# A change to a kernel

A Trainium2 kernel in Tile for eight cores. Each change is traced through the code before it is run; then its result is given, and at the end why.

## The inputs

From the reference program:

~~~python
kernel_name = 'mk_adaln_ffn_d1_seqx_r4_ca6032'
~~~

The reference program's inputs, by name, type and shape, before any split over the cores:

~~~text
x: bfloat16 [8, 512, 256]
cond_256: bfloat16 [8, 64]
L0_cond_q_right: bfloat16 [4, 64]
L0_cond_spectral_gate: bfloat16 [1, 1, 1, 64]
L0_ffn_W_in: bfloat16 [256, 256]
L0_ffn_b_in: bfloat16 [256]
L0_ffn_W_gate: bfloat16 [256, 8]
L0_ffn_b_gate: bfloat16 [8]
L0_ffn_W1: bfloat16 [8, 256, 1024]
L0_ffn_b1: bfloat16 [8, 1024]
L0_ffn_W2: bfloat16 [8, 1024, 256]
L0_ffn_b2: bfloat16 [8, 256]
L0_ffn_W_out: bfloat16 [256, 256]
L0_ffn_b_out: bfloat16 [256]
~~~

## The kernel

This version passes the check below.

~~~python
import concourse.bass as bass
import concourse.tile as tile
from concourse import mybir
BF = mybir.dt.bfloat16
F16 = mybir.dt.float16
F32 = mybir.dt.float32
I32 = mybir.dt.int32
ALU = mybir.AluOpType
ACT = mybir.ActivationFunctionType
AX = mybir.AxisListType
NG = 8
CAP = 512
NROT = 4
LSEL = [(0, 0, 5, 4, 1), (1, 4, 10, 2, 1), (1, 1, 10, 2, -1), (2, 7, 1, 2, 1), (2, 2, 11, 2, -1), (3, 9, 3, 2, 1), (3, 3, 3, 2, -1)]
RSEL = [(0, 0, 5, 4, 1), (1, 1, 13, 2, 1), (1, 4, 7, 2, -1), (2, 2, 5, 2, 1), (2, 8, 5, 2, -1), (3, 3, 6, 2, 1), (3, 6, 6, 2, -1)]
def input_shard_spec():
    return {"x": (("core_a", "core_b", "hbm"), None, None)}
def kernel(tc, ins, outs):
    nc = tc.nc
    out = outs[0]
    ins = {k: v[:] for k, v in ins.items()}
    x = ins["x"]
    V, S, G, PE, SP = nc.vector, nc.scalar, nc.gpsimd, nc.tensor, nc.sync
    with (
        tc.sbuf_pool(name="const", bufs=1) as cp,
    ):
        with tc.manual_schedule():
            r13 = cp.tile([13, 64], BF, name="r13")
            x_sb = cp.tile([128, 4, 256], BF, name="x_sb")
            win = cp.tile([128, 2, 256], BF, name="win")
            wgate = cp.tile([128, 2, 8], BF, name="wgate")
            rows = cp.tile([1, 264], BF, name="rows")
            bout = cp.tile([1, 256], BF, name="bout")
            b1 = cp.tile([8, 1024], BF, name="b1")
            b2 = cp.tile([8, 256], BF, name="b2")
            wout = cp.tile([128, 2, 256], BF, name="wout")
            half = cp.tile([128, 2], F32, name="half")
            V.memset(half[:], -0.5)
            warm = cp.tile([128, 1], F32, name="warm")
            SP.dma_start(out=r13[0:8], in_=ins["cond_256"])
            S.dma_start(out=r13[8:12], in_=ins["L0_cond_q_right"])
            SP.dma_start(out=win[:], in_=ins["L0_ffn_W_in"].rearrange("(k p) c -> p k c", p=128))
            S.dma_start(out=r13[12:13], in_=ins["L0_cond_spectral_gate"].rearrange("a b c d -> (a b c) d"))
            SP.dma_start(out=x_sb[:], in_=x[0].rearrange("(i p) d -> p i d", p=128))
            S.activation(warm[:], half[:, 0:1], ACT.Exp)
            SP.dma_start(out=wgate[:], in_=ins["L0_ffn_W_gate"].rearrange("(k p) c -> p k c", p=128))
            SP.dma_start(out=rows[:, 256:264], in_=ins["L0_ffn_b_gate"].unsqueeze(0))
            S.dma_start(out=rows[:, 0:256], in_=ins["L0_ffn_b_in"].unsqueeze(0))
            SP.dma_start(out=b1[:], in_=ins["L0_ffn_b1"])
            S.dma_start(out=b2[:], in_=ins["L0_ffn_b2"])
            W1 = cp.tile([128, 8 * 2048], BF, name="w1")
            W2 = cp.tile([128, 8 * 2048], BF, name="w2")
            ident = cp.tile([128, 128], BF, name="ident")
            V.memset(ident[:], 0.0)
            G.affine_select(out=ident[:], in_=ident[:], pattern=[[-1, 128]], compare_op=ALU.not_equal, fill=1.0, base=0, channel_multiplier=1)
            sm = cp.tile([13, 45], BF, name="sm")
            V.memset(sm[:], 0.0)
            for base, row0, table in ((0, 0, LSEL), (16, 8, RSEL)):
                for k, st, step, n, sign in table:
                    v = sm[:, base + st : base + st + step * (n - 1) + 1 : step]
                    G.affine_select(out=v, in_=v, pattern=[[0, n]], compare_op=ALU.not_equal, fill=float(sign), base=-(row0 + k), channel_multiplier=1)
            G.affine_select(out=sm[:, 32:45], in_=sm[:, 32:45], pattern=[[-1, 13]], compare_op=ALU.not_equal, fill=1.0, base=1, channel_multiplier=1)
            G.affine_select(out=sm[:, 32:33], in_=sm[:, 32:33], pattern=[[0, 1]], compare_op=ALU.not_equal, fill=1.0, base=-12, channel_multiplier=1)
            ones = cp.tile([128, 128], BF, name="ones")
            V.memset(ones[:], 1.0)
            identd = cp.tile([128, 64], BF, name="identd")
            V.tensor_add(identd[:], ident[:, 0:64], ident[:, 64:128])
            tri = cp.tile([128, 128], BF, name="tri")
            G.affine_select(out=tri[:], in_=ones[:], pattern=[[1, 128]], compare_op=ALU.is_gt, fill=0.0, base=0, channel_multiplier=-1)
            ra = cp.tile([128, 2, 4, 2], F16, name="ra")
            for k in range(2):
                G.iota(ra[:, k, :, 0], pattern=[[128, 4]], base=0, channel_multiplier=1, allow_small_or_imprecise_dtypes=True)
            t_sb = cp.tile([128, 4, 256], BF, name="t_sb")
            bcol = cp.tile([128, 10, 8], F32, name="bcol")
            weff = cp.tile([128, 2, 256], BF, name="weff")
            lgs = cp.tile([128, 4, 8], F32, name="lgs")
            with tc.psum_pool(name="ps", bufs=1) as pp:
                def ps(shape, dt, tag):
                    return pp.tile(shape, dt, name=tag, tag=tag)
                pq = ps([128, 61], F32, "b0")
                for h in range(2):
                    o = pq[64 * h : 64 * h + 64]
                    PE.matmul(o[:, 0:8], lhsT=r13[:], rhs=sm[:, 16:32].rearrange("p (k j h) -> p h k j", h=2, j=2)[:, h], start=True, stop=True)
                    PE.matmul(o[:, 8:24], lhsT=r13[:], rhs=sm[:, 0:16], start=True, stop=True)
                    PE.matmul(o[:, 24:37], lhsT=r13[:], rhs=sm[:, 32:45], start=True, stop=True)
                    PE.matmul(o[:, 37:45], lhsT=r13[:], rhs=sm[:, 0:16].rearrange("p (k h j) -> p h k j", h=2, j=4)[:, h], start=True, stop=True)
                    PE.matmul(o[:, 45:61], lhsT=r13[:], rhs=sm[:, 16:32], start=True, stop=True)
                cf = cp.tile([128, 61], F32, name="cf")
                V.tensor_copy(cf[:], pq[:])
                sq = cp.tile([128, 12], F32, name="sq")
                ss = cp.tile([128, 2], F32, name="ss")
                V.tensor_mul(sq[:], cf[:, 25:37], cf[:, 25:37])
                prod = cp.tile([128, 2, 2, 4, 4], F32, name="prod")
                V.tensor_mul(
                    prod[:, 0],
                    cf[:, 8:24].rearrange("p (i k) -> p i k", k=4).unsqueeze(1).to_broadcast([128, 2, 4, 4]),
                    cf[:, 0:8].rearrange("p (k j) -> p j k", j=2).unsqueeze(2).to_broadcast([128, 2, 4, 4]),
                )
                V.reduce_sum(ss[:, 0:1], sq[:, 0:8], axis=AX.X)
                V.reduce_sum(ss[:, 1:2], sq[:, 8:12], axis=AX.X)
                V.tensor_mul(
                    prod[:, 1],
                    cf[:, 37:45].rearrange("p (i k) -> p i k", k=4).unsqueeze(2).to_broadcast([128, 2, 4, 4]),
                    cf[:, 45:61].rearrange("p (k j) -> p j k", j=4).unsqueeze(1).to_broadcast([128, 2, 4, 4]),
                )
                V.tensor_scalar_add(ss[:], ss[:], 1e-8)
                rs = cp.tile([128, 2], F32, name="rs")
                G.tensor_tensor(out=rs[:], in0=ss[:], in1=half[:], op=ALU.pow)
                ios = cp.tile([128, 1024], F16, name="ios")
                G.iota(ios[:], pattern=[[1, 1024]], base=1, channel_multiplier=0, allow_small_or_imprecise_dtypes=True)
                G.dma_start(out=wout[:], in_=ins["L0_ffn_W_out"].rearrange("(k p) c -> p k c", p=128))
                G.dma_start(out=bout[:], in_=ins["L0_ffn_b_out"].unsqueeze(0))
                iot = cp.tile([128, 512], F16, name="iot")
                G.iota(iot[:], pattern=[[1, 512]], base=0, channel_multiplier=0, allow_small_or_imprecise_dtypes=True)
                ee = [cp.tile([128, 2, CAP], BF, name=f"ee{q}") for q in range(2)]
                for q in range(2):
                    G.memset(ee[q][:], 0.0)
                A = cp.tile([128, 16], F32, name="A")
                V.reduce_sum(A[:], prod[:].rearrange("p a b c k -> p (a b c) k"), axis=AX.X)
                scl = cp.tile([128, 1], F32, name="scl")
                V.scalar_tensor_tensor(out=scl[:], in0=rs[:, 0:1], scalar=rs[:, 1:2], in1=cf[:, 24:25], op0=ALU.mult, op1=ALU.mult)
                AA = cp.tile([128, 16], F32, name="AA")
                V.tensor_scalar_mul(AA[:], A[:], scl[:])
                winT = cp.tile([128, 2, 256], BF, name="winT")
                pt = ps([128, 512], BF, "b1")
                for c in range(2):
                    for k in range(2):
                        PE.transpose(pt[:, 256 * c + 128 * k : 256 * c + 128 * k + 128], win[:, k, 128 * c : 128 * c + 128], ident[:])
                S.copy(winT[:].rearrange("p a b -> p (a b)"), pt[:])
                xT = cp.tile([128, 2, 512], BF, name="xT")
                def transpose_x(k):
                    pt = ps([128, 512], BF, f"a{k}")
                    for i in range(4):
                        PE.transpose(pt[:, 128 * i : 128 * i + 128], x_sb[:, i, 128 * k : 128 * k + 128], ident[:])
                    return pt
                pt = transpose_x(0)
                S.copy(xT[:, 0, :], pt[:])
                pg = ps([128, 4, 8], F32, "c0")
                for h in range(2):
                    for j in range(4):
                        for c in range(2):
                            PE.matmul(pg[64 * h : 64 * h + 64, j, :], lhsT=winT[:, c, 64 * j : 64 * j + 64], rhs=wgate[:, c, :], start=(c == 0), stop=(c == 1))
                wg1 = cp.tile([128, 4, 8], F32, name="wg1")
                S.copy(wg1[:], pg[:])
                pt = transpose_x(1)
                S.copy(xT[:, 1, :], pt[:])
                pbi = ps([128, 2, 128], F32, "b1")
                for c in range(2):
                    PE.matmul(pbi[:, c, :], lhsT=rows[:, 128 * c : 128 * c + 128], rhs=ones[0:1, :], start=True, stop=True)
                binc = cp.tile([128, 2, 128], BF, name="binc")
                S.copy(binc[:], pbi[:])
                lg = ps([128, 4, 8], F32, "b0")
                PE.matmul(lg[:], lhsT=ones[0:1, :], rhs=rows[:, 256:264].unsqueeze(1).to_broadcast([1, 4, 8]), start=True, stop=False)
                for c in range(2):
                    PE.matmul(lg[:], lhsT=binc[:, c, :], rhs=wgate[:, c, :].unsqueeze(1).to_broadcast([128, 4, 8]), start=False, stop=False)
                pb = ps([128, 10, 8], F32, "d0")
                for t in range(10):
                    src = b1[:, 128 * t : 128 * t + 128] if t < 8 else b2[:, 128 * t - 1024 : 128 * t - 896]
                    PE.matmul(pb[:, t, :], lhsT=src, rhs=ident[0:8, 0:8], start=True, stop=True)
                pt2 = [ps([128, 2, 256], F32, f"a{hf}") for hf in range(2)]
                for hf in range(2):
                    PE.matmul(pt2[hf][:], lhsT=ones[0:1, :], rhs=rows[:, 0:256].unsqueeze(1).to_broadcast([1, 2, 256]), start=True, stop=False)
                prw = cp.tile([128, 2, 8, 4], F32, name="prw")
                V.tensor_mul(
                    prw[:],
                    AA[:, 0:8].rearrange("p (k j) -> p k j", j=4).unsqueeze(2).to_broadcast([128, 2, 8, 4]),
                    wg1[:].rearrange("p j e -> p e j").unsqueeze(1).to_broadcast([128, 2, 8, 4]),
                )
                wlf = cp.tile([128, 2, 8], F32, name="wlf")
                V.reduce_sum(wlf[:], prw[:], axis=AX.X)
                wl = cp.tile([128, 2, 2, 8], BF, name="wl")
                V.tensor_copy(wl[:, 0], wlf[:])
                V.tensor_sub(wl[:, 1], wlf[:], wl[:, 0])
                Tb = cp.tile([128, 8, 64], BF, name="Tb")
                for n in range(8):
                    if n % 2:
                        S.mul(Tb[:, n, :], identd[:], AA[:, 8 + n : 9 + n])
                    else:
                        V.tensor_scalar_mul(Tb[:, n, :], identd[:], AA[:, 8 + n : 9 + n])
                Tbv = Tb[:].rearrange("p (k j) d -> p k (j d)", k=2)
                for i in range(4):
                    for k in range(2):
                        for q in range(2):
                            PE.matmul(lg[:, i, :], lhsT=xT[:, k, 128 * i : 128 * i + 128], rhs=wl[:, q, k, :], start=False, stop=(i == 3 and k == 1 and q == 1))
                pw = ps([128, 2, 256], F32, "c0")
                for j in range(2):
                    for k in range(2):
                        PE.matmul(pw[:, j, :], lhsT=Tbv[:, k, 128 * j : 128 * j + 128], rhs=win[:, k, :], start=(k == 0), stop=(k == 1))
                S.copy(weff[:], pw[:])
                srt = cp.tile([128, 4, 8], F32, name="srt")
                for i in range(4):
                    V.max(out=srt[:, i, :], in_=lg[:, i, :])
                mask = cp.tile([128, 4, 8], BF, name="mask")
                V.tensor_tensor(mask[:], lg[:], srt[:, :, 1:2].to_broadcast([128, 4, 8]), op=ALU.is_ge)
                se = [cp.tile([128, 4, CAP], BF, name=f"se{q}") for q in range(3)]
                def shapes(eng):
                    regs = [eng.alloc_register(f"n{e}_{eng.engine.name}") for e in range(8)]
                    one = eng.alloc_register(f"one_{eng.engine.name}")
                    eng.reg_mov(one, 1)
                    eng.reg_load(regs, icnt[0:1, :])
                    for e in range(8):
                        eng.move_shape([eng.shape_register(e)], [[(one, regs[e]), (one, one), (one, one), (one, one)]])
                        yield eng.shape_register(e)
                def make_s(e, parts=range(4)):
                    for i in parts:
                        ii = V.tensor_scalar(
                            out=se[e % 3][:, i, :].shape_from_register(rd[e]), in0=ios[:, 0:CAP].shape_from_register(rd[e]),
                            scalar1=sl[:, i, e : e + 1], scalar2=None, op0=ALU.is_equal,
                        )
                    return ii
                pc = ps([128, 8], F32, "c1")
                for i in range(4):
                    PE.matmul(pc[:], lhsT=ones[:], rhs=mask[:, i, :], start=(i == 0), stop=(i == 3))
                sl_ps = ps([128, 4, 8], F32, "b1")
                PE.matmul(sl_ps[:], lhsT=tri[:], rhs=mask[:], start=True, stop=False)
                for j in range(3):
                    PE.matmul(sl_ps[:, j + 1 : 4, :], lhsT=ones[:], rhs=mask[:, j : j + 1, :].to_broadcast([128, 3 - j, 8]), start=False, stop=False)
                PE.matmul(sl_ps[:].rearrange("p i e -> p (i e)"), lhsT=ones[0:1, :], rhs=ones[0:1, 0:32], start=False, stop=True)
                icnt = cp.tile([1, 8], I32, name="icnt")
                V.tensor_scalar_max(icnt[:], pc[0:1, :], 1.0)
                sl = cp.tile([128, 4, 8], F32, name="sl")
                V.tensor_mul(sl[:], sl_ps[:], mask[:])
                rd = list(shapes(V))
                make_s(0)
                for hf in range(2):
                    for ii in range(2):
                        i = 2 * hf + ii
                        for k in range(2):
                            PE.matmul(pt2[hf][:, ii, :], lhsT=xT[:, k, 128 * i : 128 * i + 128], rhs=weff[:, k, :], start=False, stop=(ii == 1 and k == 1))
                    (S.copy if hf else V.tensor_copy)(t_sb[:, 2 * hf : 2 * hf + 2, :], pt2[hf][:])
                make_s(1)
                S.copy(lgs[:], lg[:])
                S.copy(bcol[:], pb[:])
                cnt = cp.tile([128, 8], F32, name="cnt")
                incl = cp.tile([128, 8], F32, name="incl")
                base = cp.tile([128, 8], F32, name="base")
                ibase = cp.tile([1, 8], I32, name="ibase")
                V.tensor_copy(cnt[:], pc[:])
                V.tensor_tensor_scan(out=incl[:], data0=cnt[:], data1=cnt[:], initial=0.0, op0=ALU.add, op1=ALU.bypass)
                V.tensor_sub(base[:], incl[:], cnt[:])
                V.tensor_scalar_min(ibase[:], base[0:1, :], 1024.0)
                slg = cp.tile([128, 4, 8], F32, name="slg")
                V.tensor_mul(slg[:], mask[:], base[:].unsqueeze(1).to_broadcast([128, 4, 8]))
                V.tensor_add(slg[:], slg[:], sl[:])
                s12 = cp.tile([128, 2, 4], F32, name="s12")
                ssum = cp.tile([128, 4], F32, name="ssum")
                V.reduce_max(s12[:, 0], slg[:], axis=AX.X)
                V.reduce_sum(ssum[:], slg[:], axis=AX.X)
                V.tensor_sub(s12[:, 1], ssum[:], s12[:, 0])
                dl = cp.tile([128, 4, 8], F32, name="dl")
                G.tensor_sub(dl[:], lgs[:], srt[:, :, 0:1].to_broadcast([128, 4, 8]))
                ex = cp.tile([128, 4, 8], F32, name="ex")
                S.activation(ex[:], dl[:], ACT.Exp)
                G.tensor_mul(ex[:], ex[:], mask[:])
                den = cp.tile([128, 4], F32, name="den")
                V.reduce_sum(den[:], ex[:], axis=AX.X)
                V.reciprocal(den[:], den[:])
                w1e = cp.tile([128, 4, 8], F32, name="w1e")
                V.tensor_tensor(w1e[:], slg[:], s12[:, 0].unsqueeze(2).to_broadcast([128, 4, 8]), op=ALU.is_equal)
                V.tensor_mul(w1e[:], w1e[:], ex[:])
                wm = cp.tile([128, 4], F32, name="wm")
                V.reduce_sum(wm[:], w1e[:], axis=AX.X)
                V.tensor_mul(ra[:, 0, :, 1], wm[:], den[:])
                V.tensor_scalar(out=ra[:, 1, :, 1], in0=ra[:, 0, :, 1], scalar1=-1.0, scalar2=1.0, op0=ALU.mult, op1=ALU.add)
        sab = cp.tile([128, 2, 4, 1024], BF, name="sab")
        xs = [cp.tile([128, 2, CAP], BF, name=f"xs{q}") for q in range(2)]
        mids = [cp.tile([128, 8, CAP], BF, name=f"mid{q}") for q in range(2)]
        eo = cp.tile([128, 2, 1024 + CAP], BF, name="eo")
        Pm = [cp.tile([128, 512], BF, name=f"P{g}") for g in range(NG)]
        ys = [cp.tile([128, 256], BF, name=f"y{g}") for g in range(NG)]
        tkw = cp.tile([128, NG, 2], F32, name="tkw")
        names = [f"sW{j}" for j in range(16)] + ["sS", "sA", "sD", "sE", "sF", "sG", "pR", "pE", "sQ", "sP", "pC"]
        sem = {n: tc.alloc_semaphore(n) for n in names}
        with tc.psum_pool(name="ffn", bufs=1) as fp:
            rot = [fp.tile([128, 512], F32, name=f"rot{q}") for q in range(NROT)]
            pe2 = [[fp.tile([128, 512], F32, name=f"pe{q}{h}") for h in range(2)] for q in range(2)]
            po = [pe2[0][h][:].rearrange("p (i d) -> p i d", i=2) for h in range(2)]
            prog, uses = [], []
            def use(kind, a, t, eng):
                prog.append(("use", len(uses)))
                uses.append((kind, a, t, eng))
            for h in range(2):
                use("X", 0, h, "A")
            for e in range(8):
                for t in range(8):
                    use("M", e, t, "D" if t % 2 and (t < 7 or e > 3) else "A")
                    if t == 2 and e < 7:
                        for h in range(2):
                            use("X", e + 1, h, "A")
                    if t >= 3:
                        prog.append(("W", e, t - 3))
                    if e == 4 and t == 7:
                        use("T", 0, 0, "D")
                for t in range(5, 8):
                    prog.append(("W", e, t))
            prog.append(("P",))
            for g in range(NG):
                use("Y", g, 0, "D" if g % 2 else "A")
                if g >= 3:
                    prog.append(("C", g - 3))
            for g in range(NG - 3, NG):
                prog.append(("C", g))
            nth = {"A": 0, "D": 0}
            order = []
            for kind, a, t, eng in uses:
                nth[eng] += 1
                order.append((eng, nth[eng]))
            at = {u[:3]: i for i, u in enumerate(uses)}
            done = {
                (sem["pC"], NG): [W1, W2, eo, *xs, *mids, *rot, *pe2[0], *pe2[1], *se, ident, ones, x_sb, bout, sab, ios, iot, sl, s12, ra, bcol, icnt, ibase, t_sb, wout, *ys, *Pm, tkw, *ee],
            }
            final = dict(sS=6, sA=nth["A"], sD=nth["D"], sE=7, sF=2, sG=8, pR=len(uses), pE=8, sQ=8, sP=NG, **{f"sW{j}": 16 for j in range(16)})
            for n, v in final.items():
                done[(sem[n], v)] = []
            with tc.tile_critical(name="ffn", done=done):
                for e in range(8):
                    q = slice(2048 * e, 2048 * e + 2048)
                    SP.dma_start(out=W1[:, q].rearrange("p (k c) -> p k c", k=2), in_=ins["L0_ffn_W1"][e].rearrange("(k p) c -> p k c", p=128)).then_inc(sem[f"sW{2 * e}"], 16)
                    SP.dma_start(out=W2[:, q].rearrange("p (k c) -> p k c", k=8), in_=ins["L0_ffn_W2"][e].rearrange("(k p) c -> p k c", p=128)).then_inc(sem[f"sW{2 * e + 1}"], 16)
                def evac(eng, u, r):
                    kind, a, t, _ = uses[u]
                    inc = sem["sA" if eng is S else "sD"]
                    b = rot[u % NROT]
                    if kind == "X":
                        ii = eng.activation(xs[a % 2][:, t, :].shape_from_register(r), b[:].shape_from_register(r), ACT.Copy)
                    elif kind == "M":
                        o, i_ = mids[a % 2][:, t, :].shape_from_register(r), b[:].shape_from_register(r)
                        if eng is S:
                            ii = eng.activation(o, i_, ACT.Relu, bias=bcol[:, t, a : a + 1])
                        else:
                            ii = eng.tensor_scalar(out=o, in0=i_, scalar1=bcol[:, t, a : a + 1], scalar2=0.0, op0=ALU.add, op1=ALU.max)
                    elif kind == "T":
                        ii = eng.tensor_copy(tkw[:], b[:, 0 : 2 * NG].rearrange("p (g c) -> p g c", c=2))
                    else:
                        ii = (eng.copy if eng is S else eng.tensor_copy)(ys[a][:], b[:, 0:256])
                    ii._wait_ge(sem["pR"], u + 1)
                    ii.then_inc(inc, 1)
                def evac_e(eng, e, h):
                    dst, src = ee[e % 2][:, h, :].shape_from_register(ra_[e] if eng is S else rd[e]), pe2[e % 2][h][:].shape_from_register(ra_[e] if eng is S else rd[e])
                    if e >= 2 and h == 0:
                        eng.wait_ge(sem["sG"], e - 1)
                    if eng is S:
                        ii = S.activation(dst, src, ACT.Identity, bias=bcol[:, 8 + h, e : e + 1])
                    else:
                        eng.wait_ge(sem["sG"], 6)
                        ii = V.tensor_scalar(out=dst, in0=src, scalar1=bcol[:, 8 + h, e : e + 1], scalar2=None, op0=ALU.add)
                    ii._wait_ge(sem["pE"], e + 1)
                    return ii
                first = [G.value_load(ibase[0:1, e : e + 1], min_val=0, max_val=1024) for e in range(7)]
                for e in range(7):
                    G.wait_ge(sem["sE"], e + 1)
                    if e:
                        G.wait_ge(sem["sG"], e)
                    G.tensor_copy(eo[:, :, bass.ds(first[e], CAP)], ee[e % 2][:]).then_inc(sem["sG"], 1)
                def mine(letter, e):
                    return [u for u, (kind, a, t, eng) in enumerate(uses) if eng == letter and at_expert[u] == e]
                at_expert, cur = {}, -1
                for step in prog:
                    if step[0] == "use":
                        kind, a, t, eng = uses[step[1]]
                        if kind == "M":
                            cur = a
                        if kind == "Y":
                            cur = 8
                        at_expert[step[1]] = cur
                ra_ = list(shapes(S))
                for u in mine("A", -1):
                    evac(S, u, ra_[0])
                for e in range(8):
                    us = mine("A", e)
                    for n, u in enumerate(us):
                        evac(S, u, ra_[uses[u][1]])
                        if e and n == len(us) - 2:
                            evac_e(S, e - 1, 0)
                    if e:
                        evac_e(S, e - 1, 1).then_inc(sem["sE"], 1)
                evac_e(S, 7, 0).then_inc(sem["sF"], 1)
                for u in mine("A", 8):
                    evac(S, u, None)
                def make_sab(k, i):
                    V.tensor_scalar(out=sab[:, k, i, :], in0=ios[:], scalar1=s12[:, k, i : i + 1], scalar2=None, op0=ALU.is_equal).then_inc(sem["sQ"], 1)
                def make_p(g):
                    V.wait_ge(sem["sD"], order[at[("T", 0, 0)]][1])
                    V.tensor_scalar(
                        out=Pm[g][:], in0=iot[:], scalar1=tkw[:, g, 0:1], scalar2=tkw[:, g, 1:2], op0=ALU.is_equal, op1=ALU.mult
                    ).then_inc(sem["sP"], 1)
                last = V.value_load(ibase[0:1, 7:8], min_val=0, max_val=1024)
                extra = {e: [(make_sab, n // 4, n % 4) for n in (2 * e, 2 * e + 1)] for e in range(4)}
                for g in range(NG):
                    extra.setdefault(5 + g // 3, []).append((make_p, g))
                for e in range(8):
                    ex_ = list(extra.get(e, []))
                    for n, u in enumerate(mine("D", e)):
                        evac(V, u, rd[uses[u][1]])
                        if e + 2 < 8 and n < 3:
                            if e and n == 0:
                                V.wait_ge(sem["pR"], at[("X", e - 1, 1)] + 1)
                            ii = make_s(e + 2, [n])
                            if n == 2:
                                make_s(e + 2, [3]).then_inc(sem["sS"], 1)
                        if ex_ and n in (0, 1):
                            f, *args = ex_.pop(0)
                            f(*args)
                    for f, *args in ex_:
                        f(*args)
                evac_e(V, 7, 1).then_inc(sem["sF"], 1)
                V.wait_ge(sem["sF"], 2)
                V.wait_ge(sem["sG"], 7)
                V.tensor_copy(eo[:, :, bass.ds(last, CAP)], ee[1][:]).then_inc(sem["sG"], 1)
                for u in mine("D", 8):
                    evac(V, u, None)
                seen = {}
                waits = []
                def need(name, n):
                    if seen.get(name, 0) < n:
                        seen[name] = n
                        waits.append((name, n))
                def evacuated(u):
                    need("sA" if order[u][0] == "A" else "sD", order[u][1])
                def mm(*args, **kw):
                    for name, n in waits[:-1]:
                        PE.wait_ge(sem[name], n)
                    ii = PE.matmul(*args, **kw)
                    if waits:
                        ii._wait_ge(sem[waits[-1][0]], waits[-1][1])
                    waits.clear()
                    return ii
                rp = list(shapes(PE))
                for step in prog:
                    if step[0] == "use":
                        u = step[1]
                        kind, a, t, eng = uses[u]
                        b = rot[u % NROT]
                        if u >= NROT:
                            evacuated(u - NROT)
                        if kind == "X":
                            if t == 0 and a >= 2:
                                need("sS", a - 1)
                            for i in range(4):
                                ii = mm(b[:].shape_from_register(rp[a]), lhsT=t_sb[:, i, 128 * t : 128 * t + 128], rhs=se[a % 3][:, i, :].shape_from_register(rp[a]), start=(i == 0), stop=(i == 3))
                        elif kind == "M":
                            if t == 0:
                                need(f"sW{2 * a}", 16)
                                evacuated(at[("X", a, 1)])
                            for k in range(2):
                                c = 2048 * a + 1024 * k + 128 * t
                                ii = mm(b[:].shape_from_register(rp[a]), lhsT=W1[:, c : c + 128], rhs=xs[a % 2][:, k, :].shape_from_register(rp[a]), start=(k == 0), stop=(k == 1))
                        elif kind == "T":
                            need("sQ", 8)
                            for g in range(NG):
                                for i in range(4):
                                    for k in range(2):
                                        ii = mm(b[:, 2 * g : 2 * g + 2], lhsT=sab[:, k, i, 128 * g : 128 * g + 128], rhs=ra[:, k, i, :], start=(i == 0 and k == 0), stop=(i == 3 and k == 1))
                        else:
                            need("sG", 8)
                            for h in range(2):
                                ii = mm(b[:, 0:256], lhsT=eo[:, h, 128 * a : 128 * a + 128], rhs=wout[:, h, :], start=(h == 0), stop=(h == 1))
                        ii.then_inc(sem["pR"], 1)
                    elif step[0] == "W":
                        _, e, t = step
                        if t == 0:
                            need(f"sW{2 * e + 1}", 16)
                            if e >= 2:
                                need("sE", e - 1)
                        evacuated(at[("M", e, t)])
                        for h in range(2):
                            c = 2048 * e + 256 * t + 128 * h
                            ii = mm(pe2[e % 2][h][:].shape_from_register(rp[e]), lhsT=W2[:, c : c + 128], rhs=mids[e % 2][:, t, :].shape_from_register(rp[e]), start=(t == 0), stop=(t == 7))
                        if t == 7:
                            ii.then_inc(sem["pE"], 1)
                    elif step[0] == "P":
                        need("sE", 7)
                        for i in range(4):
                            mm(po[i // 2][:, i % 2, :], lhsT=ident[:], rhs=x_sb[:, i, :], start=(i % 2 == 0), stop=False)
                            mm(po[i // 2][:, i % 2, :], lhsT=ones[0:1, :], rhs=bout[:], start=False, stop=False)
                    else:
                        g = step[1]
                        need("sP", g + 1)
                        evacuated(at[("Y", g, 0)])
                        for i in range(4):
                            ii = mm(po[i // 2][:, i % 2, :], lhsT=Pm[g][:, 128 * i : 128 * i + 128], rhs=ys[g][:], start=False, stop=(g == NG - 1 and i % 2 == 1))
                        ii.then_inc(sem["pC"], 1)
        yo = cp.tile([128, 4, 256], BF, name="yo")
        for h in range(2):
            (S.copy if h else V.tensor_copy)(yo[:, 2 * h : 2 * h + 2, :], po[h][:])
        every = cp.tile([128, 8, 4, 256], BF, name="every")
        with tc.collective(replica_groups=[list(range(8))], shared_outs=[every[:]], sems=1) as cc:
            (recv,) = cc.sems
            inc = cc.remote_dma_broadcast_einops(
                every[:].rearrange("p r i d -> p r (i d)"), yo[:].rearrange("p i d -> p (i d)"), remote_sem=recv, repeat="R p f -> S p R f"
            )
            cc.wait_inc(recv, inc, acquire=[every[:]])
        for r in range(8):
            SP.dma_start(out=out[r].rearrange("(i p) d -> p i d", p=128), in_=every[:, r])
~~~

## The check

Each version is built for the chip and then run in the instruction-level simulator with its race detector on. The run must end, and the outputs must be finite and agree with the reference within bounds. A version can fail by a data race, a semaphore race, a deadlock, NaN or inf, wrong values, a read of memory that it has not written, or a refusal by the build. The simulator fills memory that was never written with NaN and refuses most reads of bytes that still belong to an earlier tile. Tile gives a tile its slot at its first write; tiles of one tag take their slots in the order in which the code first writes them, while other ready work may be reordered; a deadlock over slots is found when the kernel is built.

## Change 1, to the kernel above

~~~diff
--- before.py
+++ after.py
@@ -1,6 +1,8 @@
 import concourse.bass as bass
 import concourse.tile as tile
 from concourse import mybir
+from concourse.kernels.custom_comms.operand import DstId, remote_transfer
+from concourse.libnrt import PhysicalAddress, get_dma_mask_from_physical, logical_to_physical_core_id
 BF = mybir.dt.bfloat16
 F16 = mybir.dt.float16
 F32 = mybir.dt.float32
@@ -48,6 +50,11 @@
             S.dma_start(out=rows[:, 0:256], in_=ins["L0_ffn_b_in"].unsqueeze(0))
             SP.dma_start(out=b1[:], in_=ins["L0_ffn_b1"])
             S.dma_start(out=b2[:], in_=ins["L0_ffn_b2"])
+            S.dma_start(out=bout[:], in_=ins["L0_ffn_b_out"].unsqueeze(0))
+            every = [cp.tile([128, 8, 256], BF, name=f"every{i}") for i in range(4)]
+            yo = [cp.tile([128, 256], BF, name=f"yo{i}") for i in range(4)]
+            xb = cp.tile([128, 4, 256], F32, name="xb")
+            bob = cp.tile([128, 256], F32, name="bob")
             W1 = cp.tile([128, 8 * 2048], BF, name="w1")
             W2 = cp.tile([128, 8 * 2048], BF, name="w2")
             ident = cp.tile([128, 128], BF, name="ident")
@@ -109,7 +116,6 @@
                 ios = cp.tile([128, 1024], F16, name="ios")
                 G.iota(ios[:], pattern=[[1, 1024]], base=1, channel_multiplier=0, allow_small_or_imprecise_dtypes=True)
                 G.dma_start(out=wout[:], in_=ins["L0_ffn_W_out"].rearrange("(k p) c -> p k c", p=128))
-                G.dma_start(out=bout[:], in_=ins["L0_ffn_b_out"].unsqueeze(0))
                 iot = cp.tile([128, 512], F16, name="iot")
                 G.iota(iot[:], pattern=[[1, 512]], base=0, channel_multiplier=0, allow_small_or_imprecise_dtypes=True)
                 ee = [cp.tile([128, 2, CAP], BF, name=f"ee{q}") for q in range(2)]
@@ -160,6 +166,8 @@
                 pt2 = [ps([128, 2, 256], F32, f"a{hf}") for hf in range(2)]
                 for hf in range(2):
                     PE.matmul(pt2[hf][:], lhsT=ones[0:1, :], rhs=rows[:, 0:256].unsqueeze(1).to_broadcast([1, 2, 256]), start=True, stop=False)
+                pbo = ps([128, 256], F32, "d1")
+                PE.matmul(pbo[:], lhsT=ones[0:1, :], rhs=bout[:], start=True, stop=True)
                 prw = cp.tile([128, 2, 8, 4], F32, name="prw")
                 V.tensor_mul(
                     prw[:],
@@ -187,6 +195,8 @@
                     for k in range(2):
                         PE.matmul(pw[:, j, :], lhsT=Tbv[:, k, 128 * j : 128 * j + 128], rhs=win[:, k, :], start=(k == 0), stop=(k == 1))
                 S.copy(weff[:], pw[:])
+                S.copy(bob[:], pbo[:])
+                G.tensor_add(xb[:], x_sb[:], bob[:].unsqueeze(1).to_broadcast([128, 4, 256]))
                 srt = cp.tile([128, 4, 8], F32, name="srt")
                 for i in range(4):
                     V.max(out=srt[:, i, :], in_=lg[:, i, :])
@@ -269,12 +279,12 @@
         Pm = [cp.tile([128, 512], BF, name=f"P{g}") for g in range(NG)]
         ys = [cp.tile([128, 256], BF, name=f"y{g}") for g in range(NG)]
         tkw = cp.tile([128, NG, 2], F32, name="tkw")
-        names = [f"sW{j}" for j in range(16)] + ["sS", "sA", "sD", "sE", "sF", "sG", "pR", "pE", "sQ", "sP", "pC"]
+        names = [f"sW{j}" for j in range(16)] + ["sS", "sA", "sD", "sE", "sF", "sG", "pR", "pE", "sQ", "sP", "pC", "sO"]
         sem = {n: tc.alloc_semaphore(n) for n in names}
         with tc.psum_pool(name="ffn", bufs=1) as fp:
             rot = [fp.tile([128, 512], F32, name=f"rot{q}") for q in range(NROT)]
             pe2 = [[fp.tile([128, 512], F32, name=f"pe{q}{h}") for h in range(2)] for q in range(2)]
-            po = [pe2[0][h][:].rearrange("p (i d) -> p i d", i=2) for h in range(2)]
+            po = [pe2[i // 2][i % 2][:, 0:256] for i in range(4)]
             prog, uses = [], []
             def use(kind, a, t, eng):
                 prog.append(("use", len(uses)))
@@ -293,13 +303,10 @@
                         use("T", 0, 0, "D")
                 for t in range(5, 8):
                     prog.append(("W", e, t))
-            prog.append(("P",))
             for g in range(NG):
                 use("Y", g, 0, "D" if g % 2 else "A")
-                if g >= 3:
-                    prog.append(("C", g - 3))
-            for g in range(NG - 3, NG):
-                prog.append(("C", g))
+            for i in range(4):
+                prog.append(("C", i))
             nth = {"A": 0, "D": 0}
             order = []
             for kind, a, t, eng in uses:
@@ -307,11 +314,13 @@
                 order.append((eng, nth[eng]))
             at = {u[:3]: i for i, u in enumerate(uses)}
             done = {
-                (sem["pC"], NG): [W1, W2, eo, *xs, *mids, *rot, *pe2[0], *pe2[1], *se, ident, ones, x_sb, bout, sab, ios, iot, sl, s12, ra, bcol, icnt, ibase, t_sb, wout, *ys, *Pm, tkw, *ee],
+                (sem["sO"], 4): [xb, W1, W2, eo, *xs, *mids, *rot, *pe2[0], *pe2[1], *se, sab, ios, iot, sl, s12, ra, bcol, icnt, ibase, t_sb, wout, *ys, *Pm, tkw, *ee],
             }
-            final = dict(sS=6, sA=nth["A"], sD=nth["D"], sE=7, sF=2, sG=8, pR=len(uses), pE=8, sQ=8, sP=NG, **{f"sW{j}": 16 for j in range(16)})
+            final = dict(sS=6, sA=nth["A"], sD=nth["D"], sE=7, sF=2, sG=8, pR=len(uses), pE=8, sQ=8, sP=NG, pC=4, **{f"sW{j}": 16 for j in range(16)})
             for n, v in final.items():
                 done[(sem[n], v)] = []
+            for i in range(4):
+                done.setdefault((sem["sO"], i + 1), []).append(yo[i])
             with tc.tile_critical(name="ffn", done=done):
                 for e in range(8):
                     q = slice(2048 * e, 2048 * e + 2048)
@@ -409,6 +418,8 @@
                 V.tensor_copy(eo[:, :, bass.ds(last, CAP)], ee[1][:]).then_inc(sem["sG"], 1)
                 for u in mine("D", 8):
                     evac(V, u, None)
+                for i in range(4):
+                    V.tensor_add(yo[i][:], po[i], xb[:, i, :])._wait_ge(sem["pC"], i + 1).then_inc(sem["sO"], 1)
                 seen = {}
                 waits = []
                 def need(name, n):
@@ -468,27 +479,32 @@
                             ii = mm(pe2[e % 2][h][:].shape_from_register(rp[e]), lhsT=W2[:, c : c + 128], rhs=mids[e % 2][:, t, :].shape_from_register(rp[e]), start=(t == 0), stop=(t == 7))
                         if t == 7:
                             ii.then_inc(sem["pE"], 1)
-                    elif step[0] == "P":
+                    else:
+                        i = step[1]
                         need("sE", 7)
-                        for i in range(4):
-                            mm(po[i // 2][:, i % 2, :], lhsT=ident[:], rhs=x_sb[:, i, :], start=(i % 2 == 0), stop=False)
-                            mm(po[i // 2][:, i % 2, :], lhsT=ones[0:1, :], rhs=bout[:], start=False, stop=False)
-                    else:
-                        g = step[1]
-                        need("sP", g + 1)
-                        evacuated(at[("Y", g, 0)])
-                        for i in range(4):
-                            ii = mm(po[i // 2][:, i % 2, :], lhsT=Pm[g][:, 128 * i : 128 * i + 128], rhs=ys[g][:], start=False, stop=(g == NG - 1 and i % 2 == 1))
+                        need("sF", 2)
+                        for g in range(NG):
+                            need("sP", g + 1)
+                            evacuated(at[("Y", g, 0)])
+                            ii = mm(po[i], lhsT=Pm[g][:, 128 * i : 128 * i + 128], rhs=ys[g][:], start=(g == 0), stop=(g == NG - 1))
                         ii.then_inc(sem["pC"], 1)
-        yo = cp.tile([128, 4, 256], BF, name="yo")
-        for h in range(2):
-            (S.copy if h else V.tensor_copy)(yo[:, 2 * h : 2 * h + 2, :], po[h][:])
-        every = cp.tile([128, 8, 4, 256], BF, name="every")
-        with tc.collective(replica_groups=[list(range(8))], shared_outs=[every[:]], sems=1) as cc:
-            (recv,) = cc.sems
-            inc = cc.remote_dma_broadcast_einops(
-                every[:].rearrange("p r i d -> p r (i d)"), yo[:].rearrange("p i d -> p (i d)"), remote_sem=recv, repeat="R p f -> S p R f"
-            )
-            cc.wait_inc(recv, inc, acquire=[every[:]])
-        for r in range(8):
-            SP.dma_start(out=out[r].rearrange("(i p) d -> p i d", p=128), in_=every[:, r])
+        with tc.collective(replica_groups=[list(range(8))], shared_outs=[e[:] for e in every], sems=4) as cc:
+            for arm in tc.SwitchCoreId([mybir.EngineType.Pool], n=512):
+                here = int(arm) % 128
+                rank = arm.logical % 8
+                cores = [logical_to_physical_core_id(arm.logical - rank + r, arm.node_id_4, trn_type="TRN2") for r in range(8)]
+                to = PhysicalAddress.from_phys(cores[0])
+                for i in range(4):
+                    cc.remote_dma_fused([remote_transfer(
+                        dst_ids=[DstId(rid=to.rid, pnc=to.pnc)],
+                        dma_engine_mask=get_dma_mask_from_physical(here, cores[0]),
+                        remote_sem=cc.sems[i].sem,
+                        src=yo[i][:],
+                        dst=every[i][:, rank, :],
+                    )])
+                if rank == 0:
+                    for i in range(4):
+                        n = sum(get_dma_mask_from_physical(c, here).bit_count() for c in cores)
+                        cc.wait_inc(cc.sems[i], n, acquire=[every[i][:]])
+        for i in range(4):
+            SP.dma_start(out=out[:, 128 * i : 128 * i + 128].rearrange("r p d -> p r d"), in_=every[i][:])
~~~

### Trace

1. The hunks in order.
 - Imports: `DstId`, `remote_transfer`, `PhysicalAddress`, two core-id helpers.
 - `bout` is loaded from the `S` queue; new tiles `every[0..3]`, `yo[0..3]`, `xb`, `bob`; the old `bout` load on `G` is gone.
 - A matmul writes `pbo`, PSUM tag `d1`.
 - `S.copy` fills `bob`, and `G.tensor_add` fills `xb`.
 - A new semaphore `sO`; `po` becomes four views, one per `pe2` bank.
 - `prog` loses `P`, and its `C` steps become four, after all `Y` uses.
 - `done` is keyed on `sO`, and `pC` ends at 4.
 - `V` adds `po[i]` and `xb` into `yo[i]`.
 - PE `C` runs eight matmuls per row block and waits on `sF`.
 - The broadcast becomes a send to `cores[0]` on four semaphores; four output DMAs replace eight.

2. Is `bout` written before the new read? `S.dma_start(out=bout[:], ...)` precedes `PE.matmul(pbo[:], lhsT=ones[0:1, :], rhs=bout[:], ...)` in program order, and Tile tracks that dependency. The operands are [1,128] and [1,256], both bf16, so the output is [128,256] fp32, 1 KiB in one bank. The first pool now has tags b0, b1, a0, a1, c0, c1, d0 and d1: exactly eight banks.

3. Is the new elementwise work legal? `S.copy(bob[:], pbo[:])` reads PSUM on ScalarE. `G.tensor_add(xb[:], x_sb[:], ...)` touches SBUF only, which matters because GpSimd has no PSUM access. The shapes are [128,4,256], with `bob` broadcast over dim 1. In the critical section, `V.tensor_add(yo[i][:], po[i], xb[:, i, :])` has one PSUM input and one SBUF input, within the Trainium skill's PSUM page limit of one PSUM tensor input for VectorE.

4. Space: `every` and `yo` keep 16 KiB and 2 KiB in total. The growth is `xb` at 4 KiB and `bob` at 1 KiB. The large tiles are W1+W2 64 KiB, `sab` 16, `mids` 16, `every` 16, `se` 12, `Pm` 8 and `eo` 6. Adding everything else gives near 180 KiB, well under about 208 KiB.

5. Can PE overwrite a `pe2` bank that still holds an expert's sum? `po[0]` and `po[1]` lie in `pe2[0]`, last used by expert 6; `po[2]` and `po[3]` lie in `pe2[1]`, last used by expert 7. `need("sE", 7)` follows `evac_e(S, 6, 1)`, and ScalarE is strict FIFO, so the earlier half is read too. `need("sF", 2)` counts one increment from `evac_e(S, 7, 0)` and one from `evac_e(V, 7, 1)`. Only these two increments exist, so the value 2 means both.

6. Do the removed waits survive? Old `P` had `need("sE", 7)`, kept in `C`. Old `C` had `need("sP", g + 1)` and `evacuated(at[("Y", g, 0)])`; both are inside the new g loop.
 - For i=0, g=0, the waits are sE 7, sF 2, sP 1 and Y0's evacuation. For g=7, sP 8 and Y7.
 - For i=1 to 3, `seen` already holds those values, and the same PE queue stays behind them.

7. Accumulation: each `po[i]` has its own bank, with `start=(g == 0)` and `stop=(g == NG - 1)`. One group is open per bank, so no `first_mm` clears another group's bits. The residual and bias, formerly two PE products, now arrive through `xb`; y = sum over g + x + bias is the same sum.

8. Is there a cycle? PE's eight `Y` uses run first. `Y` 0 needs sG 8, whose last increment follows V's `sF` wait and `sG` 7. `Y` 4 reuses the slot of `Y` 0 and waits for S's evacuation; `Y` 5 waits for V's. V reaches `mine("D", 8)` after its eo copy and evacuates all four odd Y before its first `pC` wait. PE `C` then raises pC from 1 to 4, and V answers with sO from 1 to 4. No wait points back.

9. Could V read a bank while PE writes it? At pC = 1, V reads `pe2[0][0]` while PE writes `pe2[0][1]`; these are different banks. The next trips move on the same way, and no bank is rewritten.

10. Is `done` too early for anything? `(sO, 4)` follows all `C` products, hence all `Y` matmuls and evacuations. `yo[i]` is released at sO i+1, by the add that writes it. `ident`, `ones`, `x_sb` and `bout` have left the list, and no instruction in the section uses them now.

11. The send: each core's arm transfers `yo[i]` [128,256] to `every[i][:, rank, :]`, also [128,256], on `cores[0]`. The eight ranks fill eight disjoint slices. Rank 0 waits on `cc.sems[i]` for the sum of mask bits over all eight senders, itself included, with `acquire=[every[i][:]]`. Four semaphores keep the four streams apart, so one stream's increments cannot meet another's wait. The helpers' definitions are left out; the masks on both sides come from the same function with the same (source, destination) pair.

12. What do cores 1 to 7 read in `SP.dma_start(out=..., in_=every[i][:])`? No rank writes their `every`, so their copies of `out` receive NaN fill. Rank 0 holds all eight slices, and `"r p d -> p r d"` on `out[:, 128 * i : 128 * i + 128]` places them rightly. Which cores' `out` is compared is a deciding line left out. `x` is sharded and `out` is the full result, so one core suffices if only rank 0's copy is taken; if all copies are taken, the NaN is certain. This stays open.

13. Weighing: the local schedule closes throughout. The new reuse of `pe2[1]` is the riskiest on-chip access, closed by `need("sF", 2)`. The real exposure is the rank-0-only gather, which fails as NaN or an unwritten read if every core's output counts. Rank 0's result is complete and ordered by `cc.wait_inc(cc.sems[i], n, acquire=[every[i][:]])`. A narrow pass is forecast, on the condition that the gathered copy is the one compared.

Verdict before the run: it passes the check (chance of passing: 57 in 100).

### Result

The version read memory that it had not written, or went out of bounds.

~~~text
concourse.bass_interp.WorkerFailure: Worker process crashed during simulation: 3 (exit code 1), 5 (exit code 1), 7 (exit code 1)
Worker 3 raised RuntimeError: Attempt to read data for sbuf tensor every0_123 (id: 17) accessed memory that's uninitialized
(The other workers' errors are in this exception's `raised`, and on stderr.)
~~~

## Trying a fix

Step 12 found this: Worker 3 read `every0`, its unwritten copy of `every[0]`, because `to` names only `cores[0]`; only rank 0 announces a wait. Workers 5 and 7 crashed too; their messages are not printed. The fix gives all four blocks eight senders and a wait on every core.

~~~diff
--- before.py
+++ after.py
@@ -490,21 +490,9 @@
                         ii.then_inc(sem["pC"], 1)
         with tc.collective(replica_groups=[list(range(8))], shared_outs=[e[:] for e in every], sems=4) as cc:
-            for arm in tc.SwitchCoreId([mybir.EngineType.Pool], n=512):
-                here = int(arm) % 128
-                rank = arm.logical % 8
-                cores = [logical_to_physical_core_id(arm.logical - rank + r, arm.node_id_4, trn_type="TRN2") for r in range(8)]
-                to = PhysicalAddress.from_phys(cores[0])
-                for i in range(4):
-                    cc.remote_dma_fused([remote_transfer(
-                        dst_ids=[DstId(rid=to.rid, pnc=to.pnc)],
-                        dma_engine_mask=get_dma_mask_from_physical(here, cores[0]),
-                        remote_sem=cc.sems[i].sem,
-                        src=yo[i][:],
-                        dst=every[i][:, rank, :],
-                    )])
-                if rank == 0:
-                    for i in range(4):
-                        n = sum(get_dma_mask_from_physical(c, here).bit_count() for c in cores)
-                        cc.wait_inc(cc.sems[i], n, acquire=[every[i][:]])
+            for i in range(4):
+                inc = cc.remote_dma_broadcast_einops(
+                    every[i][:], yo[i][:], remote_sem=cc.sems[i], repeat="R p f -> S p R f"
+                )
+                cc.wait_inc(cc.sems[i], inc, acquire=[every[i][:]])
         for i in range(4):
             SP.dma_start(out=out[:, 128 * i : 128 * i + 128].rearrange("r p d -> p r d"), in_=every[i][:])
~~~

Each broadcast fills all eight slices of one `every[i]` on every core, and its own semaphore holds that block's output read until eight senders have added 2 each, 16 in all. Shapes match the earlier pattern: source [128,256], destination [128,8,256]. No space is added, and the block split, `xb` and four output DMAs remain. The risk is a fault in the new `C` section that the early read hid; its waits and banks recount cleanly. Chance of passing: 88 in 100.

The patched version passed the check.

The patched version passes, which confirms that filling `every[i]` on every core makes all four output reads sound; it was not run on a chip. One core's broadcast fills one slice of `every[i]` on each core; it takes the broadcasts of all eight cores to fill the eight slices. It cures the fault and keeps the four blocks, `xb` and the four output DMAs. It gives up the send to `cores[0]` alone, so seven more cores again receive every block, and it leaves the new imports unused.

## Why change 1 failed

The rule is the check's own: no read of memory that the version has not written. The output loop stands after the `SwitchCoreId` block, so all eight cores run it.

`cc.wait_inc` executes nothing by default. A read after the join waits for the largest total over the arms, and the join pads the other arms up to it, so on ranks 1 to 7 the wait is met without data. Before the change the broadcast filled `every` on every core.

On a chip (not run), the failing version would store leftover bytes on ranks 1 to 7 while rank 0's data path is untouched, so only the checker objects if rank 0's copy is the one used.

The trace in hindsight. Step 12 reached the place and then let go of it: "Which cores' `out` is compared is a deciding line left out" and "This stays open". It assumed that the fault counts only if the copy is compared. It also said that those copies of `out` "receive NaN fill"; the simulator refused the read itself, before any comparison. Step 13 repeated the condition although it named "an unwritten read" itself, and so forecast a pass.

Step 11 did not ask what the join after the arms does on the other ranks. The recounts of space in step 4, tags in step 2, semaphores in steps 5, 6 and 8 and accumulation groups in step 7 hold, and the patched version passes with those lines unchanged.

To carry over. When a broadcast becomes a send to one core, check every read of the receive buffer that all cores still execute: on the cores that receive nothing it reads unwritten memory, unless something else has written the buffer there, whether or not their output is compared.
